# A change to a kernel

A Trainium2 kernel in raw Bass. Each change is traced through the code before it is run; then its result is given, and at the end why.

## The inputs

The reference program's inputs, by name, type and shape:

~~~text
L0_attn_x: float32 [4, 512, 256]
L0_attn_Wqkv: float32 [768, 256]
L0_attn_b_qkv: float32 [768]
L0_attn_Wout: float32 [256, 256]
L0_attn_b_out: float32 [256]
L0_ffn_lut: float32 [16]
L0_ffn_gate_idx: int32 [688, 256]
L0_ffn_up_idx: int32 [688, 256]
L0_ffn_down_idx: int32 [256, 688]
L1_attn_Wq: float32 [256, 256]
L1_attn_Wk: float32 [256, 64]
L1_attn_Wv: float32 [256, 64]
L1_attn_Wproj: float32 [256, 256]
L1_ffn_shared_w1: float32 [2, 256, 176]
L1_ffn_shared_b1: float32 [2, 176]
L1_ffn_shared_w2: float32 [2, 176, 256]
L1_ffn_shared_b2: float32 [2, 256]
L1_ffn_routed_w1: float32 [16, 256, 176]
L1_ffn_routed_b1: float32 [16, 176]
L1_ffn_routed_w2: float32 [16, 176, 256]
L1_ffn_routed_b2: float32 [16, 256]
L1_ffn_centroids: float32 [16, 256]
L1_ffn_bias: float32 [16]
~~~

## The kernel

This version passes the check below. Parts that the changes do not touch are left out, as marked.

~~~python
from contextlib import ExitStack
import numpy as np
import concourse.bass as bass
from concourse import mybir
F32 = mybir.dt.float32
F32R = mybir.dt.float32r
BF16 = mybir.dt.bfloat16
I32 = mybir.dt.int32
ACT = mybir.ActivationFunctionType
ALU = mybir.AluOpType
AX = mybir.AxisListType
P = 128
BATCHES = 4
SEQ = 512
D = 256
DH = D // P
TT = SEQ // P
TILES = BATCHES * TT
EPS = 1e-5
HEADS = 16
HD = D // HEADS
KV = 4
FF = 688
FT = -(-FF // P)
FW = [min(P, FF - P * m) for m in range(FT)]
LUT = 16
NS, NR, EF, TOPK = 2, 16, 176, 4
RT = NR * EF // P
ST = -(-NS * EF // P)
MT = RT + ST
MW = [P] * RT + [min(P, NS * EF - P * m) for m in range(ST)]
# ... lines 32 to 38 stand in the diff
            "ctx", "ctx_hi", "ctx_lo", "o", "x", "bias")
def hi_lo(x):
    u = np.asarray(x, np.float32)
    m, e = np.frexp(u.astype(np.float64))
    hi = np.ldexp(np.round(m * 4096) / 4096, e).astype(np.float32)
    return hi, (u - hi).astype(np.float32)
def constants():
    c = {}
    c["c_ident"] = np.eye(P, dtype=np.float32)
    q = np.arange(P)
# ... lines 49 to 54 left out
    place = np.zeros((P, 4, HEADS // 4, P), np.float32)
# ... lines 56 to 65 left out
    m = np.arange(1, HEADS + 1, dtype=np.float32) * np.float32(8.0 / HEADS)
    slopes = (np.float32(1.0) / np.float32(2.0) ** m).astype(np.float32)
    s_hi, s_lo = hi_lo(slopes * np.float32(4.0))
    qx = np.zeros((P, HEADS), np.float32)
# ... lines 70 to 82 left out
def kernel_program(nc, t, out):
    with ExitStack() as top:
        def sb(ctx, name, shape, dt=F32):
            return ctx.enter_context(nc.sbuf_tensor(name, shape, dt))
        def sem(name):
            return top.enter_context(nc.semaphore(name))
        PS = top.enter_context(nc.psum_tensor("PS", [P, 8, 512], F32))
        X = sb(top, "X", [P, TILES, D])
# ... lines 91 to 117 left out
        def ln_stats_dve(dve, b, g):
            for j in range(TT):
                dve.bn_stats(LST[:, j, :], X[:, bass.ds(b * TT + j, 1), :]).then_inc(ln_stats, 1)
            m_even, v_even, m_odd, v_odd = (LST[:, :, k] for k in (1, 2, 4, 5))
            dve.wait_ge(ln_stats, g * TT + TT)
            dve.tensor_tensor(LTMP[:, 0, :], m_even, m_odd, ALU.subtract).then_inc(ln_parts, 1)
# ... lines 124 to 136 left out
        def ln_norm_dve(dve, b, g, par):
            dve.wait_ge(ln_rstd, g + 1)
            for j in range(TT):
                dve.tensor_scalar(XN[:, par, j, :], X[:, bass.ds(b * TT + j, 1), :], LMEAN[:, j:j + 1],
                                  LRS[:, j:j + 1], ALU.subtract, ALU.mult).then_inc(xn_ready, 1)
        def ln_transpose_pe(pe, g, par, banks):
            pe.wait_ge(xn_ready, g * TT + TT)
            for f in range(DH):
                for j in range(TT):
                    mm = pe.transpose(PS[:, banks[f], j * P:(j + 1) * P],
                                      XN[:, par, j, f * P:(f + 1) * P], IDENT[:])
                mm.then_inc(xt_done, 1)
        def ln_hi_act(act, g, par, banks):
            for f in range(DH):
                act.wait_ge(xt_done, g * DH + f + 1)
                act.activation(XH[:, par, f, :], PS[:, banks[f], :], ACT.Copy).then_inc(xh_ready, 1)
        def ln_lo_dve(dve, g, par, banks):
            for f in range(DH):
                dve.wait_ge(xh_ready, g * DH + f + 1)
                dve.tensor_tensor(XL[:, par, f, :], PS[:, banks[f], :], XH[:, par, f, :].bitcast(F32),
                                  ALU.subtract).then_inc(xl_ready, 1)
        def three_passes(pe, psum, w_hi, w_lo, x_hi, x_lo, start, stop):
            pe.matmul(psum, w_hi, x_hi, start=start, stop=False)
            pe.matmul(psum, w_lo, x_hi, start=False, stop=False)
            return pe.matmul(psum, w_hi, x_lo, start=False, stop=stop)
# ... lines 162 to 164 left out
        ms = {n: sem("m_" + n) for n in (
            "raw0", "raw1", "raw2", "raw3", "w_hi", "w_lo", "const", "bs_sum", "sel", "zero", "ct_hi", "ct_lo",
            "b2_hi", "b2_lo", "logits", "scores", "gate_steps", "g2", "gt", "gt_ready",
            "hid", "gbc", "relu", "h", "hh", "hl", "h_used", "xn_added")}
        a0 = {n: sem("a0_" + n) for n in ATT_SEMS}
        a1 = {n: sem("a1_" + n) for n in ATT_SEMS}
        def start_sync(sp):
            for q in (a0["row"], a1["row"]):
                sp.sem_inc(q, ONE)
            sp.dma_start(IDENT[:], t["c_ident"]).then_inc(ident_in, 16)
        def start_pool(pool):
            for q in (fs["hl"], ms["hl"], a0["ctx_lo"], a1["ctx_lo"]):
                pool.sem_inc(q, ONE)
            pool.memset(MHALF[:], -0.5).then_inc(ready, 1)
            pool.wait_ge(ready, 1)
        def start_dve(dve):
            for q in (x_updated, fs["h"], ms["h"], a0["smax"], a0["x"], a1["smax"], a1["x"]):
                dve.sem_inc(q, ONE)
# ... lines 183 to 185 left out
        def start_pe(pe):
            for q in (y_done, fs["h_used"], ms["h_used"], a0["pv"], a1["pv"]):
                pe.sem_inc(q, ONE)
            pe.wait_ge(ident_in, 16)
        def start_act(act):
            for q in (y_copied, fs["silu"], ms["relu"], a0["exp"], a1["exp"], a0["pv_copied"], a1["pv_copied"]):
                act.sem_inc(q, ONE)
            for b in range(BATCHES):
                act.dma_start(X[:, b * TT:(b + 1) * TT, :],
                              t["L0_attn_x"][b].rearrange("(j p) d -> p j d", p=P)).then_inc(ins, 16)
        def ring(s, n, k, depth):
            return ONE + s * n + max(k - depth + 1, 0)
        def next_batch(i, u):
            return 2 * i + 1 if u == 0 else 2 - 2 * i
        def epilogue_copy_act(act, e, bias):
            act.wait_ge(y_done, ONE + e * DH + 1)
            if bias is None:
                act.activation(YS[:, 0, :], PS[:, 6, :], ACT.Copy).then_inc(y_copied, 1)
            else:
                act.activation(YS[:, 0, :], PS[:, 6, :], ACT.Identity, bias=bias[:, 0:1]).then_inc(y_copied, 1)
        def epilogue_copy_dve(dve, e, bias):
            dve.wait_ge(y_done, ONE + e * DH + 2)
# ... lines 208 to 211 left out
        def epilogue_transpose_pe(pe, e, g, follows=True):
            pe.wait_ge(y_copied, ONE + e * DH + DH)
# ... lines 214 to 221 left out
        def epilogue_add_dve(dve, e, b):
            for jj in range(2):
                dve.wait_ge(yt_done, e * 2 + jj + 1)
                xs = X[:, bass.ds(b * TT + 2 * jj, 2), :]
                dve.scalar_tensor_tensor(out=xs, in0=PS[:, jj, :].rearrange("p (j d) -> p j d", j=2), scalar=0.5,
                                         in1=xs, op0=ALU.mult, op1=ALU.add).then_inc(x_updated, 1)
        def ffn_weights(keep):
            WG = sb(keep, "WGU", [P, 2, 2, DH, FF], F32R)
            WD = sb(keep, "WD", [P, 2, FT, D], F32R)
            with ExitStack() as ctx:
# ... lines 232 to 246 left out
                with nc.Block() as block:
                    @block.sync
                    def _(sp):
                        sp.dma_start(LB[:], t["L0_ffn_lut"].partition_broadcast(P)).then_inc(fs["lut"], 16)
                        start_sync(sp)
                        full = (FT - 1) * P
                        for gu, (name, s_) in enumerate((("L0_ffn_gate_idx", "idx_gate"), ("L0_ffn_up_idx", "idx_up"))):
                            sp.dma_start(IX[:, gu, 0:FT - 1, :],
                                         t[name][0:full, :].rearrange("(o p) d -> p o d", p=P)).then_inc(fs[s_], 16)
                            sp.dma_start(IX[0:FF - full, gu, FT - 1, :], t[name][full:FF, :]).then_inc(fs[s_], 16)
                        sp.dma_start(IXD[:], t["L0_ffn_down_idx"].rearrange("(h p) f -> p h f", p=P)).then_inc(fs["idx_down"], 16)
# ... lines 258 to 280 left out
                    def _(dve):
                        start_dve(dve)
                        for n in range(len(units)):
                            make_masks(dve, n, range(POOL_FROM), fs["masks_dve"])
                            if n == 0:
                                for k in range(LUT):
                                    dve.wait_ge(fs["diag_hi"], k + 1)
                                    dve.scalar_tensor_tensor(out=DHL[:, k, 1, :], in0=IDENT[:], scalar=LB[:, k:k + 1],
                                                             in1=DHL[:, k, 0, :].bitcast(F32), op0=ALU.mult,
                                                             op1=ALU.subtract).then_inc(fs["diag_lo"], 1)
# ... lines 291 to 316 left out
                    def _(act):
# ... lines 318 to 320 left out
                        for k in range(LUT):
                            act.activation(DHL[:, k, 0, :], IDENT[:], ACT.Copy,
                                           scale=LB[:, k:k + 1]).then_inc(fs["diag_hi"], 1)
                        for n in range(len(units)):
                            for i, (cols, w, orows, dst) in enumerate(sums(n)):
                                q = 2 * n + i
                                act.wait_ge(fs["sums"], q + 1)
                                act.activation(dst, PS[0:orows, 2 + q % 4, 0:2 * w].rearrange("p (a n) -> p a n", a=2),
                                               ACT.Copy).then_inc(fs["sums_used"], 1)
# ... lines 330 to 332 left out
        def ffn_phase(phase, occ, WG, WD, e0):
            with ExitStack() as ctx:
# ... lines 335 to 345 left out
                def _(pe):
                    for i, u, b, s, e, g in steps(pe):
# ... lines 348 to 357 left out
                        def down(m):
                            w = FW[m]
                            pe.wait_ge(fs["hl"], ONE + s * FT + m + 1)
# ... lines 361 to 368 left out
                        pe.wait_ge(y_copied, ONE + e * DH)
# ... lines 370 to 373 left out
                        pe.wait_ge(x_updated, ONE + e * 2)
# ... lines 375 to 378 left out
                def _(act):
                    for i, u, b, s, e, g in steps(act):
# ... lines 381 to 385 left out
                        def hi(m):
                            act.wait_ge(fs["h"], ONE + s * FT + m + 1)
                            if m >= 2:
                                act.wait_ge(fs["h_used"], ONE + s * (FT - 1) + m - 1)
                            else:
                                act.wait_ge(y_done, ONE + e * DH)
                            act.activation(HH[0:FW[m], m % 2, :], HF[0:FW[m], m % 2, :], ACT.Copy).then_inc(fs["hh"], 1)
                        for m in range(FT):
                            if m >= 1:
                                hi(m - 1)
                            silu(m)
                        hi(FT - 1)
# ... lines 398 to 400 left out
                def _(dve):
                    for i, u, b, s, e, g in steps(dve):
                        nb = next_batch(i, u)
                        for m in range(FT):
                            w = FW[m]
                            dve.wait_ge(fs["silu"], ONE + s * FT + m + 1)
# ... lines 407 to 418 left out
                def _(pool):
                    for i, u, b, s, e, g in steps(pool):
                        for m in range(FT):
                            w = FW[m]
                            pool.wait_ge(fs["hh"], s * FT + m + 1)
                            pool.tensor_tensor(HL[0:w, m % 2, :], HF[0:w, m % 2, :], HH[0:w, m % 2, :].bitcast(F32),
                                               ALU.subtract).then_inc(fs["hl"], 1)
                            if m == 0:
                                ln_rstd_pool(pool, g + 1)
        def moe_phase(phase, occ, e0):
            with ExitStack() as ctx:
# ... lines 430 to 433 left out
                W = mb("W", [P, MT, 2, DH * P + D], F32R)
# ... lines 435 to 457 left out
                LAST = 4 * len(PHASES) - 1
                CONST = 5 * 16
                @block.sync
                def _(sp):
                    for k in range(MT):
                        if k >= RING:
                            sp.wait_ge(ms["w_lo"], occ * MT + k - RING + 1)
                        sp.dma_start(WRAW[:, k % RING, :], t["m_w"][k]).then_inc(ms[f"raw{k % RING}"], 16)
# ... lines 466 to 469 left out
                def _(act):
                    for dst, name in ((CR, "m_centroids"), (B1, "m_b1"), (B2R, "m_b2"), (BS2, "m_bs2")):
                        act.dma_start(dst[:], t[name]).then_inc(ms["const"], 16)
                    act.dma_start(RB[:], t["L1_ffn_bias"].partition_broadcast(P)).then_inc(ms["const"], 16)
# ... lines 474 to 477 left out
                    def gates_in(r):
                        act.wait_ge(ms["gt"], r + 1)
                        act.activation(GT[:, r % 2, :], PS[:, 1, :], ACT.Copy).then_inc(ms["gt_ready"], 1)
                    def split_hi(k):
                        m = MORDER[k]
                        act.wait_ge(ms[f"raw{k % RING}"], raw_loads(k))
                        act.activation(W[:, m, 0, :], WRAW[:, k % RING, :], ACT.Copy).then_inc(ms["w_hi"], 1)
                    for b, par, s, e, g in STEPS:
# ... lines 486 to 496 left out
                        def hi(k):
                            m, w = MORDER[k], MW[MORDER[k]]
                            if m >= RT:
                                act.wait_ge(ms["relu"], ONE + s * MT + k + 1)
                            else:
                                act.wait_ge(ms["h"], ONE + s * RT + k - ST + 1)
                            if k >= 2:
                                act.wait_ge(ms["h_used"], ring(s, MT - 1, k, 2))
                            else:
                                act.wait_ge(y_done, ONE + e * DH)
                            act.activation(HH[0:w, k % 2, :], HF[0:w, k % 2, :], ACT.Copy).then_inc(ms["hh"], 1)
                        if b == 0:
                            split_hi(0)
                            act.wait_ge(ms["const"], occ * CONST + CONST)
                            act.activation(CT[:, 0, :, :], CR[:], ACT.Copy).then_inc(ms["ct_hi"], 1)
                            split_hi(1)
                            act.activation(B2[:, 0, :], B2R[:], ACT.Copy).then_inc(ms["b2_hi"], 1)
                        for k in range(MT):
# ... lines 515 to 519 left out
                            if k >= 1:
                                hi(k - 1)
                            if k == ST and b == 0:
                                gates_in(s)
                            if k == 13 and g < LAST:
                                ln_hi_act(act, g + 1, 1 - par, (0, 1))
# ... lines 526 to 529 left out
                        hi(MT - 1)
                        epilogue_copy_act(act, e, BS)
                @block.gpsimd
                def _(pool):
                    pool.wait_ge(ms["zero"], 3 * occ + 3)
                    pool.dma_start(SEL[0:2 * NR, :, :].rearrange("p m c -> p (m c)"), t["c_sel"]).then_inc(ms["sel"], 16)
                    for b, par, s, e, g in STEPS:
                        def split_lo(k):
                            m = MORDER[k]
                            pool.wait_ge(ms["w_hi"], occ * MT + k + 1)
                            pool.tensor_tensor(W[:, m, 1, :], WRAW[:, k % RING, :], W[:, m, 0, :].bitcast(F32),
                                               ALU.subtract).then_inc(ms["w_lo"], 1)
# ... lines 542 to 544 left out
                        for k in range(MT):
# ... lines 546 to 549 left out
                            pool.tensor_tensor(HL[0:w, k % 2, :], HF[0:w, k % 2, :], HH[0:w, k % 2, :].bitcast(F32),
                                               ALU.subtract).then_inc(ms["hl"], 1)
# ... lines 552 to 554 left out
                def _(dve):
                    for dst, v in ((SEL[:].bitcast(F32), 0.0), (SC[:, :, NR:], PAD), (G2[:].bitcast(F32), 0.0)):
                        dve.memset(dst, v).then_inc(ms["zero"], 1)
                    dve.wait_ge(ms["ct_hi"], occ + 1)
                    dve.tensor_tensor(CT[:, 1, :, :], CR[:], CT[:, 0, :, :].bitcast(F32), ALU.subtract).then_inc(ms["ct_lo"], 1)
                    dve.wait_ge(ms["const"], CONST * (occ + 1))
                    dve.tensor_tensor(BS[:], BS2[:, 0, :], BS2[:, 1, :], ALU.add).then_inc(ms["bs_sum"], 1)
                    dve.wait_ge(ms["b2_hi"], occ + 1)
                    dve.tensor_tensor(B2[:, 1, :], B2R[:], B2[:, 0, :].bitcast(F32), ALU.subtract).then_inc(ms["b2_lo"], 1)
                    dve.wait_ge(ms["zero"], 3 * occ + 3)
# ... lines 565 to 580 left out
                    def gate_values(r):
# ... lines 582 to 589 left out
                        link(dve.tensor_reduce(GS[:, 0, :], GK[:], AX.X, ALU.add))
# ... lines 591 to 596 left out
                        dve.tensor_tensor(G2[:, :, NR:2 * NR], GK[:], G2[:, :, 0:NR].bitcast(F32),
                                          ALU.subtract).then_inc(ms["g2"], 1)
                    for b, par, s, e, g in STEPS:
# ... lines 600 to 605 left out
                        for r in range(RT):
                            k = ST + r
                            dve.wait_ge(ms["relu"], ONE + s * MT + k + 1)
# ... lines 609 to 612 left out
                            if g < LAST:
                                if r == 2:
                                    ln_stats_dve(dve, (b + 1) % BATCHES, g + 1)
                                if r == 4:
                                    ln_norm_dve(dve, (b + 1) % BATCHES, g + 1, 1 - par)
                                if r == 11:
                                    ln_lo_dve(dve, g + 1, 1 - par, (0, 1))
                            if r == 7:
                                xs = X[:, b * TT:(b + 1) * TT, :]
                                dve.scalar_tensor_tensor(out=xs, in0=XN[:, par, :, :], scalar=0.5, in1=xs,
# ... lines 623 to 632 left out
                def _(pe):
                    for b, par, s, e, g in STEPS:
# ... lines 635 to 639 left out
                        def router(r, par):
                            for j in range(TT):
                                tok = slice(j * P, (j + 1) * P)
                                for f in range(DH):
                                    dst = PS[:, 0, j * NR:(j + 1) * NR]
                                    for n, (x_, c_) in enumerate(((XH, 0), (XL, 0), (XH, 1))):
                                        mm = pe.matmul(dst, x_[:, par, f, tok], CT[:, c_, f, :],
# ... lines 647 to 653 left out
                        def up(k):
                            m, w = MORDER[k], MW[MORDER[k]]
                            if b == 0:
                                pe.wait_ge(ms["w_lo"], occ * MT + k + 1)
                            pe.wait_ge(ms["relu"], ring(s, MT, k, 2))
                            for f in range(DH):
                                cols = slice(f * P, f * P + w)
                                mm = three_passes(pe, PS[0:w, 2 + k % 2, :], W[:, m, 0, cols], W[:, m, 1, cols],
                                                  XH[:, par, f, :], XL[:, par, f, :], f == 0, f == DH - 1)
                            mm.then_inc(ms["hid"], 1)
                        def down(k):
                            m, w = MORDER[k], MW[MORDER[k]]
                            pe.wait_ge(ms["hl"], ONE + s * MT + k + 1)
                            for f in range(DH):
                                cols = slice(DH * P + f * P, DH * P + (f + 1) * P)
                                mm = three_passes(pe, PS[:, 6 + f, :], W[0:w, m, 0, cols], W[0:w, m, 1, cols],
# ... lines 670 to 675 left out
                        for k in range(MT):
                            up(k)
                            if k == 0 and b == 0:
                                pe.wait_ge(ms["ct_lo"], occ + 1)
                                pe.wait_ge(x_updated, ONE + e * 2)
                                router(s, par)
# ... lines 682 to 692 left out
                            if k == 12 and g < LAST:
                                pe.wait_ge(x_updated, ONE + e * 2)
                                ln_transpose_pe(pe, g + 1, 1 - par, (0, 1))
                            if k == 15 and b < BATCHES - 1:
                                pe.wait_ge(xl_ready, (g + 1) * DH + DH)
                                router(s + 1, 1 - par)
                            if k == 20 and b < BATCHES - 1:
                                gates_transposed(s + 1)
                            if k == LAG:
                                pe.wait_ge(y_copied, ONE + e * DH)
# ... lines 703 to 712 left out
        def attn_phase(phase, first_layer):
            A = a0 if first_layer else a1
            TILE_ORDER = (0, 2, 1, 3) if first_layer else (0, 2, 1)
            NI = len(TILE_ORDER)
            NK = 8 if first_layer else 2
            NV = 2 if first_layer else 1
            VH = HEADS if first_layer else KV
            COLS = 3 * D if first_layer else 2 * D + 3 * KV * HD
            QUADS = HEADS // 4
            O0 = DH * COLS
            K0 = 2 * D
            V0 = 2 * D if first_layer else K0 + 2 * KV * HD
            with ExitStack() as ctx:
                def ab(name, shape, dt=F32):
                    return sb(ctx, f"{name}_{phase}", shape, dt)
                W = ab("W", [P, 2, O0 + QUADS * D], F32R)
# ... lines 729 to 734 left out
                QZ = ab("QZ", [P, HEADS, SEQ], F32R)
# ... lines 736 to 739 left out
                NM = ab("NM", [P, TT, HEADS])
                MROW = ab("MROW", [4, 2, SEQ], F32R)
                TRI = [sum(SEQ - P * x for x in range(kt)) for kt in range(TT + 1)]
                PT = ab("PT", [P, 2, 2, TRI[TT]])
                WR = PT[:].rearrange("p a b n -> p (a b n)")[:, 0:O0 + QUADS * D]
# ... lines 745 to 747 left out
                if first_layer:
                    QX = ab("QX", [P, HEADS])
# ... lines 750 to 753 left out
                    COS = ab("COS", [P, SEQ])
                    SIN = ab("SIN", [P, SEQ])
                    RA = ab("RA", [P, 2, SEQ])
                    RB_ = ab("RB", [P, 2, SEQ])
                    RC = ab("RC", [P, 3, SEQ])
                block = ctx.enter_context(nc.Block())
                def steps(eng):
                    with eng.Fori(0, BATCHES // 2) as i:
# ... lines 762 to 768 stand in the diff
                    if k // 2 + 1 < HEADS // 2:
                        core.append(("PLACE", k // 2 + 1))
                    for kk in (k, k + 1):
                        if kk == k + 1 and 0 <= x < 2 * HEADS:
                            core.append(("ST", x))
                        if kk < 4 * HEADS:
                            core.append(("S", kk))
                        if kk >= 17 and (kk - 17) % 16 == 0 and (kk - 17) // 16 < QUADS:
# ... lines 777 to 779 left out
                    if 0 <= x - 2 < 2 * HEADS:
                        core.append(("PV", x - 2))
                    for name, at in (("COPY", 9), ("SUMS", 10), ("SPREAD", 11), ("HI", 12)):
                        if x >= at and (x - at) % 8 == 0 and (x - at) // 8 < QUADS:
                            core.append((name, (x - at) // 8))
                    core += [("OUT", q) for q, at in enumerate((34, 36, 37, 38)) if x == at]
                for name, n in (("PLACE", 8), ("S", 64), ("NMT", 4), ("ST", 32), ("PV", 32), ("COPY", 4),
                                ("SUMS", 4), ("SPREAD", 4), ("HI", 4), ("OUT", 4), ("LN_T", 1)):
                    assert [x for x in core if x[0] == name] == [(name, y) for y in range(n)], name
                def bank7_read(a, event):
                    done = [x for x in core[:core.index(event)] if x[0] in ("NMT", "SUMS", "SPREAD")]
                    if not done:
# ... lines 792 to 797 stand in the diff
                def _(sp):
                    sp.dma_start(WR, t["a0_w" if first_layer else "a1_w"]).then_inc(A["load"], 16)
                    consts = [(PICK[:], t["c_pick"]), (KX[:], t["c_kx"])]
                    if first_layer:
                        consts += [(BQK[:], t["a0_bqk"]), (BVB[:], t["a0_bv"].partition_broadcast(P)),
                                   (BOB[:], t["a0_bo"].partition_broadcast(P)), (QX[:], t["c_qx"])]
                    else:
                        consts += [(COS[:], t["c_cos"]), (SIN[:], t["c_sin"])]
                    for dst, src in consts:
                        sp.dma_start(dst, src).then_inc(A["const"], 16)
# ... lines 808 to 818 stand in the diff
                    pool.dma_start(PLACE[:].rearrange("p a b c -> p (a b c)"), t["c_place"]).then_inc(A["cast"], 16)
                    pool.dma_start(IDB[:], t["c_ident"]).then_inc(A["cast"], 16)
                    pool.dma_start(MKB[:], t["c_mask"]).then_inc(A["cast"], 16)
                    pool.dma_start(MTB[:], t["c_maskT"]).then_inc(A["cast"], 16)
                    if first_layer:
                        pool.wait_ge(A["const"], N_CONST)
                    for i, u, b, a, g in steps(pool):
                        if first_layer:
                            pool.wait_ge(xn_ready, g * TT + TT)
                            xs = X[:, bass.ds(b * TT, TT), :]
                            pool.tensor_tensor(xs, xs, BOB[:].unsqueeze(1).broadcast_to([P, TT, D]),
                                               ALU.add).then_inc(A["bias"], 1)
                        else:
                            for n, tile in enumerate(TILE_ORDER):
                                w = P if tile < 2 else KV * HD
                                pool.wait_ge(A["rope"], 6 * a + 2 * n + 2)
                                pool.tensor_tensor(RC[0:w, tile, :], RA[0:w, n % 2, :], RB_[0:w, n % 2, :],
                                                   ALU.add).then_inc(A["sum"], 1)
                                pool.wait_ge(A["hi"], NI * a + n + 1)
                                pool.tensor_tensor(QKL[0:w, tile, :], RC[0:w, tile, :], QKH[0:w, tile, :].bitcast(F32),
                                                   ALU.subtract).then_inc(A["lo"], 1)
                        for kind, k in core:
                            if kind == "LN_STATS":
                                ln_rstd_pool(pool, g + 1)
                            if kind == "HI":
                                pool.wait_ge(A["ctx_hi"], 4 * a + k + 1)
                                pool.tensor_tensor(QKL[:, k, :], YS[:, k % 2, :], QKH[:, k, :].bitcast(F32),
                                                   ALU.subtract).then_inc(A["ctx_lo"], 1)
                @block.scalar
                def _(act):
                    act.wait_ge(A["load"], 16)
                    act.activation(W[:, 0, :], WR, ACT.Copy).then_inc(A["w_hi"], 1)
                    act.wait_ge(A["const"], N_CONST)
                    for i, u, b, a, g in steps(act):
                        for n, tile in enumerate(TILE_ORDER):
                            if first_layer:
                                act.wait_ge(A["proj"], NI * a + n + 1)
                                act.activation(QKH[:, tile, :], PS[:, n, :], ACT.Identity,
                                               bias=BQK[:, tile:tile + 1]).then_inc(A["hi"], 1)
                            else:
                                w = P if tile < 2 else KV * HD
                                act.wait_ge(A["sum"], NI * a + n + 1)
                                act.activation(QKH[0:w, tile, :], RC[0:w, tile, :], ACT.Copy).then_inc(A["hi"], 1)
                        for kind, k in core:
                            if kind == "PLACE":
                                act.wait_ge(A["place_q"], 8 * a + k + 1)
                                for half in range(2):
                                    rows = slice(64 * half, 64 * half + 64)
                                    z = 2 * k + half
                                    if first_layer:
                                        act.activation(QZ[rows, z, :], PS[rows, 6 + k % 2, :], ACT.Identity,
                                                       bias=QX[rows, z:z + 1]).then_inc(A["qz"], 1)
                                    else:
                                        act.activation(QZ[rows, z, :], PS[rows, 6 + k % 2, :],
# ... lines 873 to 879 stand in the diff
                                n = SEQ - P * kt
                                if kt == 0:
                                    act.wait_ge(A["pv"], ring(a, 8, p, 2))
                                for zi in range(2):
                                    v = 2 * k + zi
                                    act.wait_ge(A["st"], 64 * a + v + 1)
                                    act.activation(PT[:, p % 2, zi, TRI[kt]:TRI[kt] + n], PS[:, 3 + v % 3, 0:n],
                                                   ACT.Exp, scale=0.25).then_inc(A["exp"], 1)
                            if kind == "COPY":
                                act.wait_ge(A["pv"], ONE + 8 * a + 2 * k + 2)
                                act.wait_ge(A["ctx_lo"], ring(a, 4, k, 2))
                                act.activation(YS[:, k % 2, :], PS[:, 6, :], ACT.Copy).then_inc(A["pv_copied"], 1)
                            if kind == "HI":
                                act.wait_ge(A["ctx"], 4 * a + k + 1)
                                act.activation(QKH[:, k, :], YS[:, k % 2, :], ACT.Copy).then_inc(A["ctx_hi"], 1)
                            if kind == "LN_T":
                                ln_hi_act(act, g + 1, 1 - u, (0, 1))
                @block.vector
                def _(dve):
                    dve.memset(QZ[:].bitcast(F32), 0.0).then_inc(A["zero"], 1)
                    dve.memset(V[:, :, :, HD:], 1.0).then_inc(A["zero"], 1)
                    dve.wait_ge(A["w_hi"], 1)
                    dve.tensor_tensor(W[:, 1, :], WR, W[:, 0, :].bitcast(F32), ALU.subtract).then_inc(A["w_lo"], 1)
                    dve.wait_ge(A["const"], N_CONST)
                    for i, u, b, a, g in steps(dve):
                        nb = next_batch(i, u)
                        for n, tile in enumerate(TILE_ORDER):
                            if first_layer:
                                dve.wait_ge(A["hi"], NI * a + n + 1)
                                dve.scalar_tensor_tensor(out=QKL[:, tile, :], in0=PS[:, n, :],
                                                         scalar=BQK[:, tile:tile + 1],
                                                         in1=QKH[:, tile, :].bitcast(F32), op0=ALU.add,
                                                         op1=ALU.subtract).then_inc(A["lo"], 1)
                            else:
                                w = P if tile < 2 else KV * HD
                                dve.wait_ge(A["proj"], NI * a + n + 1)
                                if n == 2:
                                    dve.wait_ge(A["sum"], NI * a + 1)
                                dve.tensor_tensor(RA[0:w, n % 2, :], PS[0:w, 2 * n, :], COS[0:w, :],
                                                  ALU.mult).then_inc(A["rope"], 1)
                                dve.tensor_tensor(RB_[0:w, n % 2, :], PS[0:w, 2 * n + 1, :], SIN[0:w, :],
                                                  ALU.mult).then_inc(A["rope"], 1)
                        for jj in range(NV):
                            dve.wait_ge(A["v"], NV * a + jj + 1)
                            if first_layer:
                                dve.tensor_tensor(V[:, 2 * jj:2 * jj + 2, :, 0:HD],
                                                  PS[:, 4 + jj, :].rearrange("p (j h d) -> p j h d", j=2, h=HEADS),
                                                  BVB[:].rearrange("p (h d) -> p h d", d=HD).unsqueeze(1).broadcast_to([P, 2, HEADS, HD]),
                                                  ALU.add).then_inc(A["v_ready"], 1)
                            else:
                                dve.tensor_copy(V[:, :, :, 0:HD],
                                                PS[:, 6, 0:TT * KV * HD].rearrange("p (j h d) -> p j h d", j=TT, h=KV)).then_inc(A["v_ready"], 1)
                        for kind, k in core:
                            if kind == "PLACE" and k < NK:
                                dve.wait_ge(A["place_k"], NK * a + k + 1)
                                dve.tensor_tensor(KS[:, k, :], PS[:, 4 + k % 2, :], KX[:], ALU.add).then_inc(A["kz"], 1)
# ... lines 936 to 942 stand in the diff
                            if kind == "LN_NORM":
                                ln_norm_dve(dve, nb, g + 1, 1 - u)
                            if kind == "LN_T":
                                ln_lo_dve(dve, g + 1, 1 - u, (0, 1))
                            if kind == "SUMS":
                                dve.wait_ge(A["sums"], 4 * a + k + 1)
                                if k:
                                    dve.wait_ge(A["spread"], 4 * a + k)
# ... lines 951 to 955 left out
                                dve.tensor_tensor(YS[:, k % 2, :], YS[:, k % 2, :], PS[:, 7, :],
                                                  ALU.mult).then_inc(A["ctx"], 1)
                        if first_layer:
                            dve.wait_ge(A["bias"], a + 1)
                        for jj in range(2):
                            dve.wait_ge(A["o"], 2 * a + jj + 1)
                            xs = X[:, bass.ds(b * TT + 2 * jj, 2), :]
                            dve.tensor_tensor(xs, PS[:, 2 + 2 * jj:4 + 2 * jj, 0:D], xs, ALU.add).then_inc(A["x"], 1)
                @block.tensor
                def _(pe):
                    pe.wait_ge(A["w_lo"], 1)
                    pe.wait_ge(A["cast"], 64)
                    pe.wait_ge(A["zero"], 2)
                    pe.wait_ge(A["const"], N_CONST)
                    for i, u, b, a, g in steps(pe):
                        xh, xl = XH[:, u, :, :], XL[:, u, :, :]
                        def w_cols(part, f, c0, n):
                            return W[:, part, f * COLS + c0:f * COLS + c0 + n]
                        def project(dst, c0, n):
                            for f in range(DH):
                                mm = three_passes(pe, dst, w_cols(0, f, c0, n), w_cols(1, f, c0, n), xh[:, f, :],
                                                  xl[:, f, :], f == 0, f == DH - 1)
                            return mm
                        pe.wait_ge(xl_ready, g * DH + DH)
                        pe.wait_ge(A["x"], ONE + 2 * a)
                        for n, tile in enumerate(TILE_ORDER):
                            if first_layer:
                                project(PS[:, n, :], tile * P, P).then_inc(A["proj"], 1)
                            else:
# ... lines 985 to 987 left out
                                mm.then_inc(A["proj"], 1)
                        pe.wait_ge(A["pv_copied"], ONE + 4 * a)
                        w = VH * HD
                        for j in range(TT):
                            tok = slice(j * P, (j + 1) * P)
                            dst = PS[:, 4 + j // 2, (j % 2) * w:(j % 2 + 1) * w] if first_layer else PS[:, 6, j * w:(j + 1) * w]
                            for f in range(DH):
                                mm = three_passes(pe, dst, xh[:, f, tok], xl[:, f, tok], w_cols(0, f, V0, w),
                                                  w_cols(1, f, V0, w), f == 0, f == DH - 1)
                            if not first_layer and j == TT - 1 or first_layer and j % 2:
                                mm.then_inc(A["v"], 1)
                        for kind, k in core:
                            if kind == "PLACE":
                                tl, cc = divmod(k, 4)
                                if cc == 0:
                                    pe.wait_ge(A["lo"], NI * a + (2 if tl == 0 else NI))
                                if k == 0:
                                    pe.wait_ge(A["v_ready"], NV * a + NV)
                                if k >= 2:
                                    pe.wait_ge(A["qz"], 16 * a + 2 * (k - 1))
                                pe.matmul(PS[:, 6 + k % 2, :], PLACE[:, 0, cc, :], QKH[:, tl, :], start=True, stop=False)
                                pe.matmul(PS[:, 6 + k % 2, :], PLACE[:, 1, cc, :], QKL[:, tl, :], start=False,
                                          stop=True).then_inc(A["place_q"], 1)
                                if k < NK:
                                    if k >= 2:
                                        pe.wait_ge(A["kz"], NK * a + k - 1)
                                    r, src = (P, 2 + tl) if first_layer else (KV * HD, 2)
                                    pe.matmul(PS[:, 4 + k % 2, :], PLACE[0:r, 2, cc, :], QKH[0:r, src, :], start=True, stop=False)
                                    pe.matmul(PS[:, 4 + k % 2, :], PLACE[0:r, 3, cc, :], QKL[0:r, src, :], start=False,
                                              stop=True).then_inc(A["place_k"], 1)
                            if kind == "S":
                                z, qt = divmod(k, TT)
                                if qt == 0:
                                    pe.wait_ge(A["qz"], 16 * a + z + 1)
                                    pe.wait_ge(A["kz"], NK * a + kidx(z) + 1)
                                if k == 2:
                                    pe.wait_ge(A["lo"], NI * a + NI)
                                tok = slice(qt * P, (qt + 1) * P)
                                if k >= 3:
                                    pe.wait_ge(A["smax"], ring(a, 64, k, 3))
                                pe.matmul(PS[:, k % 3, 0:P * (qt + 1)], QZ[:, z, tok],
                                          KS[:, kidx(z), 0:P * (qt + 1)], start=True, stop=False)
                                pe.matmul(PS[:, k % 3, tok], IDB[:], MKB[:], start=False, stop=True).then_inc(A["s"], 1)
                            if kind == "NMT":
                                pe.wait_ge(A["smax"], ONE + 64 * a + 16 * (k + 1))
                                pe.wait_ge(*bank7_read(a, (kind, k)))
                                for qt in range(TT):
                                    mm = pe.transpose(PS[0:4, 7, qt * P:(qt + 1) * P], NM[:, qt, 4 * k:4 * k + 4], IDENT[:])
                                mm.then_inc(A["mt"], 1)
                            if kind == "ST":
                                n, kt = divmod(k, TT)
# ... lines 1039 to 1045 stand in the diff
                                        pe.wait_ge(A["exp"], ring(a, 64, v, 3))
                                    pe.matmul(PS[:, 3 + v % 3, 0:SEQ - P * kt], KS[:, kidx(z), kt * P:(kt + 1) * P],
                                              QZ[:, z, kt * P:SEQ], start=True, stop=False)
                                for v in (2 * k, 2 * k + 1):
                                    pe.matmul(PS[:, 3 + v % 3, 0:P], IDB[:], MTB[:], start=False,
                                              stop=True).then_inc(A["st"], 1)
                            if kind == "PV":
                                n, kt = divmod(k, TT)
                                pe.wait_ge(A["exp"], ONE + 64 * a + 2 * k + 2)
                                if k % 8 == 0:
                                    pe.wait_ge(A["pv_copied"], ONE + 4 * a + k // 8)
                                for zi in range(2):
                                    z = 2 * n + zi
                                    vh = z if first_layer else (z // 8) * 2 + z % 2
                                    rows = slice(32 * (z % 4), 32 * (z % 4) + 32)
                                    mm = pe.matmul(PS[rows, 6, kt * P:SEQ], V[:, kt, vh, :],
                                                   PT[:, n % 2, zi, TRI[kt]:TRI[kt + 1]], start=kt == 0,
# ... lines 1063 to 1065 left out
                            if kind == "SUMS":
                                pe.wait_ge(A["pv_copied"], ONE + 4 * a + k + 1)
# ... lines 1068 to 1080 left out
                            if kind == "LN_T":
                                pe.wait_ge(A["smax"], ONE + 64 * a + 64)
                                ln_transpose_pe(pe, g + 1, 1 - u, (0, 1))
                            if kind == "OUT":
                                if k == 0:
                                    pe.wait_ge(A["exp"], ONE + 64 * a + 64)
                                pe.wait_ge(A["ctx_lo"], ONE + 4 * a + k + 1)
                                cols = slice(O0 + k * D, O0 + (k + 1) * D)
                                for j in range(TT):
                                    tok = slice(j * P, (j + 1) * P)
                                    mm = three_passes(pe, PS[:, 2 + j, 0:D], QKH[:, k, tok], QKL[:, k, tok],
                                                      W[:, 0, cols], W[:, 1, cols], k == 0, k == QUADS - 1)
                                    if k == QUADS - 1 and j % 2:
                                        mm.then_inc(A["o"], 1)
        def run(kinds, first_phase, WG=None, WD=None):
            for phase, kind in enumerate(kinds, first_phase):
                seen = PHASES[:phase].count(kind)
                e0 = BATCHES * sum(x in ("ffn", "moe") for x in PHASES[:phase])
                if kind == "ffn":
                    ffn_phase(phase, seen, WG, WD, e0)
                elif kind == "moe":
                    moe_phase(phase, seen, e0)
                else:
                    attn_phase(phase, kind == "attn0")
        lut_phases = max([n + 1 for n, x in enumerate(PHASES) if x == "ffn"], default=0)
# ... lines 1106 to 1126 left out
        with ExitStack() as keep:
            if lut_phases:
                WG, WD = ffn_weights(keep)
                run(PHASES[:lut_phases], 0, WG, WD)
        run(PHASES[lut_phases:], lut_phases)
        with nc.Block() as block:
            @block.sync
            def _(sp):
                for b in range(BATCHES):
                    sp.dma_start(out[b].rearrange("(j p) d -> p j d", p=P),
                                 X[:, b * TT:(b + 1) * TT, :]).then_inc(stored, 16)
                sp.wait_ge(stored, 16 * BATCHES)
# ... lines 1139 to 1143 left out
def layouts(x):
# ... lines 1145 to 1165 left out
    def out_rows(w_out, head):
        rows = np.zeros((4, 4, 2 * HD, D), np.float32)
        for z in range(HEADS):
# ... lines 1169 to 1172 left out
    a["a0_w"] = np.concatenate([qkv_columns(x["L0_attn_Wqkv"].T), out_rows(x["L0_attn_Wout"].T, lambda z: z)], 1)
# ... lines 1174 to 1179 left out
    a["a1_w"] = np.concatenate([qkv_columns(w), out_rows(x["L1_attn_Wproj"],
# ... lines 1181 to 1197 left out
~~~

## The check

Each version is built for the chip and then run in the instruction-level simulator with its race detector on. The run must end, and the outputs must be finite and agree with the reference within bounds. A version can fail by a data race, a semaphore race, a deadlock, NaN or inf, wrong values, a read of memory that it has not written, or a refusal by the build. The simulator fills memory that was never written with NaN and refuses most reads of bytes that still belong to an earlier tile.

## Change 1, to the kernel above

~~~diff
--- before.py
+++ after.py
@@ -32,7 +32,7 @@
 MORDER = list(range(RT, MT)) + list(range(RT))
 PAD = -1.0e30
 ONE = 1
-PHASES = ["ffn", "attn0", "ffn", "moe", "attn1", "moe"]
+PHASES = ["attn1"]
 ATT_SEMS = ("load", "w_hi", "w_lo", "const", "cast", "zero", "proj", "rope", "sum", "hi", "lo", "v", "v_ready",
             "place_q", "qz", "place_k", "kz", "s", "smax", "mt", "mrow", "row", "st", "exp", "pv", "pv_copied",
             "sums", "recip", "recip_wide", "spread",
@@ -762,7 +762,7 @@
                         for u in range(2):
                             b = 2 * i + u
                             yield i, u, b, b, 4 * phase + b
-                LEAD = 24
+                LEAD = 36
                 core = [("PLACE", 0)]
                 for k in range(0, 2 * (4 * QUADS * 2 + 8) + LEAD, 2):
                     x = (k - LEAD) // 2
@@ -792,6 +792,8 @@
                         return A["qz"], 16 * a + 16
                     kind, k = done[-1]
                     return A[{"NMT": "mrow", "SUMS": "recip", "SPREAD": "ctx"}[kind]], 4 * a + k + 1
+                def nm_column(z):
+                    return 4 * (z // 4) + 2 * (z % 2) + z % 4 // 2
                 def kidx(z):
                     return z // 2 if first_layer else z // 8
                 @block.sync
@@ -808,11 +810,10 @@
                     for i, u, b, a, g in steps(sp):
                         for y in range(QUADS):
                             sp.wait_ge(A["mrow"], 4 * a + y + 1)
-                            for zi in range(4):
-                                z = 4 * y + zi
-                                row = 64 * (z % 2) + 50
-                                sp.dma_start(QZ[row:row + 1, z, :].bitcast(F32),
-                                             MROW[zi:zi + 1, y % 2, :].bitcast(F32)).then_inc(A["row"], 16)
+                            for par in range(2):
+                                row = 64 * par + 50
+                                sp.dma_start(QZ[row:row + 1, 4 * y + par:4 * y + par + 3:2, :].bitcast(F32),
+                                             MROW[2 * par:2 * par + 2, y % 2, :].bitcast(F32)).then_inc(A["row"], 16)
                 N_CONST = 16 * (6 if first_layer else 4)
                 @block.gpsimd
                 def _(pool):
@@ -873,7 +874,7 @@
                                                        ACT.Copy).then_inc(A["qz"], 1)
                             if kind == "NMT":
                                 act.wait_ge(A["mt"], 4 * a + k + 1)
-                                act.wait_ge(A["row"], ONE + 256 * a + 64 * max(k - 1, 0))
+                                act.wait_ge(A["row"], ONE + 128 * a + 32 * max(k - 1, 0))
                                 act.activation(MROW[:, k % 2, :], PS[0:4, 7, :], ACT.Copy).then_inc(A["mrow"], 1)
                             if kind == "ST":
                                 p, kt = divmod(k, TT)
@@ -936,7 +937,7 @@
                             if kind == "S":
                                 z, qt = divmod(k, TT)
                                 dve.wait_ge(A["s"], 64 * a + k + 1)
-                                dve.tensor_reduce(NM[:, qt, z:z + 1], PS[:, k % 3, 0:P * (qt + 1)], AX.X, ALU.max,
+                                dve.tensor_reduce(NM[:, qt, nm_column(z):nm_column(z) + 1], PS[:, k % 3, 0:P * (qt + 1)], AX.X, ALU.max,
                                                   negate=True).then_inc(A["smax"], 1)
                             if kind == "LN_STATS":
                                 ln_stats_dve(dve, nb, g + 1)
@@ -1039,7 +1040,7 @@
                                 if k == 0:
                                     pe.wait_ge(A["kz"], NK * a + NK)
                                 if k % 8 == 0:
-                                    pe.wait_ge(A["row"], ONE + 256 * a + 64 * (k // 8 + 1))
+                                    pe.wait_ge(A["row"], ONE + 128 * a + 32 * (k // 8 + 1))
                                 for zi in range(2):
                                     z, v = 2 * n + zi, 2 * k + zi
                                     if v >= 3:
~~~

### Trace

1. The hunks in order.
- `PHASES = ["attn1"]`: only the second attention runs, as phase 0.
- `LEAD = 24` becomes 36: this shifts ST, PV, COPY, SUMS, SPREAD, HI and OUT in `core` against S and NMT.
- `nm_column(z)` is new: a column permutation inside each group of four heads of NM.
- Sync queue: four one-row DMAs per quad become two two-row DMAs (MROW to QZ rows 50 and 114, semaphore `row`).
- ACT NMT wait: 256/64 becomes 128/32.
- DVE S: the NM column becomes `nm_column(z)`.
- PE ST wait: 256/64 becomes 128/32.

2. PHASES. `lut_phases = max([...], default=0)` is 0, so `ffn_weights` is skipped and `run(PHASES[0:], 0)` calls `attn_phase(0, False)`. Then g = b and a = b, both 0 to 3. The start hooks must come from the setup lines before `with ExitStack() as keep`, which are left out. `max(..., default=0)` plainly provides for a list without an ffn. Whether the reference follows the list is not visible. The printed lines show no fault here.

3. Permutation. For z = 0, 1, 2, 3, `4 * (z // 4) + 2 * (z % 2) + z % 4 // 2` gives 0, 2, 1, 3. For z = 13 it gives 12 + 2 + 0 = 14, and for z = 15 it gives 12 + 2 + 1 = 15. The map is a bijection inside each quad, so the transpose of `NM[:, qt, 4 * k:4 * k + 4]` still reads only columns of its own four heads. These are covered by `smax >= ONE + 64 * a + 16 * (k + 1)`. MROW rows become z0, z2, z1, z3.

4. DMA contents. For par = 0, the target is QZ row 50, heads 4y and 4y+2, and the source is MROW rows 0:2, which hold z0 and z2. For par = 1, the target is row 114, heads 4y+1 and 4y+3, and the source is rows 2:4, which hold z1 and z3. For y = 3, par = 1 the slice is 13:16:2, in bounds for 16 heads. Both sides have 1024 fp32 elements. The target steps heads along the free dimension of one partition, and the source steps partitions only in dim 0, which is what the Trainium skill's DMA page asks for. The shapes are [1, 2, 512] and [2, 512]. Whether the builder balances the unit dimension is not shown, so no finding rests on it.

5. Counts. Each quad now adds 2 × 16 = 32, and a batch adds 128. With the initial `sem_inc(q, ONE)`, the PE at ST k = 0, 8, 16, 24 of a = 0 waits for 33, 65, 97, 129. At a = 3 the last wait is 1 + 384 + 128 = 513, which equals the total. ACT at NMT k = 0, 1, 2, 3 waits for 1, 1, 33, 65. The totals agree, so no wait is out of reach. The question left is whether each value identifies its own DMAs.

6. Schedule before the change. NMT q is appended at kk = 17 + 16q, so in the trips k = 16, 32, 48, 64. ST x is appended at k = LEAD + 2x. With LEAD = 24, ST 0, 8, 16, 24 sit at k = 24, 40, 56, 72. The PE order was therefore NMT0, ST0 with its `row` wait, NMT1, ST8 with its wait, NMT2, and so on. Quad 1's DMAs need `mrow` 2, which needs `mt` 2, which the PE issues only after its ST0 wait has passed. At each wait, only the DMAs of the awaited quad could still be outstanding.

7. Schedule after the change. With LEAD = 36, ST 0, 8, 16, 24 sit at k = 36, 52, 68, 84. The order is NMT0 (16), NMT1 (32), ST0 (36), NMT2 (48), ST8 (52), NMT3 (64), ST16 (68), ST24 (84). Each of the first three waits now follows the next quad's NMT. Does something else hold quad 1's DMAs until quad 0's have landed?
- PE NMT1 waits for `smax` and for `bank7_read`. The last bank 7 user is NMT0, so the wait is `mrow >= 4 * a + 1`, not `row`.
- ACT NMT1 waits for `mt` and for `row >= ONE + 128 * a + 32 * max(0, 0)`, which is only the previous batch.
- The sync queue has just `sp.wait_ge(A["mrow"], 4 * a + y + 1)` before issuing and no wait on `row`.
So at y = 1 it may issue two more DMAs while the two of y = 0 are in flight.

8. Consequence at ST0, a = 0. `row` starts at 1, and up to four DMAs, 64 increments, may be outstanding. The PE waits for 33. The Trainium skill's DMA page says a DMA's increments come from engines finishing independently, that completion is not FIFO per issuing engine, and that two DMAs in flight on one semaphore can let a wait pass before the earlier has landed. Thus 33 can be reached with increments of quad 1 while part of QZ[50 or 114, 0..3] is still being written. The ST matmul then reads `QZ[:, z, kt * P:SEQ]`, with nothing else ordering that read after the DMA. The issue order of the sync queue does not close this.

9. The same at the other waits. ST8 waits for 65 after NMT2, and ST16 for 97 after NMT3, each with two or more quads possibly outstanding. ACT's NMT2 wait for 33, which guards `MROW[:, 0, :]`, used to be backed by the PE having passed the wait for quad 1. Now it too can be met by quad 1's increments, so MROW could be overwritten while quad 0's DMA reads it. ST24 waits for the full 129 and is unambiguous.

10. Remaining effects of LEAD. The loop ends at k = 114, x = 39, so OUT at 38 is still produced. SUMS0 and SPREAD0 fall at k = 56 and 58, between NMT2 and NMT3. `bank7_read` for NMT3 then picks SPREAD0, that is `ctx >= 4 * a + 1`, incremented by DVE after its last bank 7 read. QKH is overwritten by HI from k = 60, long after the last PLACE at k = 12. The SUMS and LN placement lines are partly left out. No cycle appears: the `row` waits need only earlier NMTs.

11. Weighing. The halved counts and the permutation are consistent. The larger LEAD removed the interleaving that made each `row` wait refer to one quad, and this holds on every schedule as a missing order. The expected first report is a wait on `row` that increments of two quads' DMAs can meet. The resulting unordered QZ read is its data-race face, ranked second. A reference that ignores the shortened phase list would give wrong values, but only after the race report.

Verdict before the run: it fails with a semaphore race (chance of passing: 9 in 100).

### Result

The version failed with a semaphore race.

~~~text
SemaphoreRace: PE (I-2307) waits for semaphore $218 a1_row >= 33, which can be met by SP (I-169) (incremented it to 17), SP (I-170) (incremented it to 33) and also by SP (I-174) (incremented it to 49), SP (I-175) (incremented it to 65): on hardware the wait may pass after either.
~~~

## Trying a fix

Steps 7 to 9 found this: the wait on `a1_row` for 33 counts I-169 and I-170, yet I-174 and I-175 of the next quad may also raise it. One added wait on SP per quad restores that order for PE and ACT alike and keeps `LEAD = 36`.

~~~diff
--- before.py
+++ after.py
@@ -811,4 +811,5 @@
                         for y in range(QUADS):
                             sp.wait_ge(A["mrow"], 4 * a + y + 1)
+                            sp.wait_ge(A["row"], ONE + 128 * a + 32 * y)
                             for par in range(2):
                                 row = 64 * par + 50
~~~

Before quad y, SP waits for all 32 increments of each earlier quad, so later increments follow the counted ones at every `row` wait. At a = 0, y = 0 the target is 1, which `start_sync` supplies; at a = 3, y = 3 it is 481, below 513. SP waits only on its own earlier DMAs, so no cycle arises. The shortened `PHASES` and the left-out LN placement may still hide a second fault, though the printed waits give no sign of one. Chance of passing: 88 in 100.

The patched version gave wrong values.

~~~text
output 0 (4, 512, 256): relative error 7.932e-01 (under 2e-2 is asked for); farthest at (1, 500, 66): -2.074345111846924 for -12.331644058227539
~~~

### A second try, on top of the first

The semaphore race is gone, so the first patch closed it, and a fault that it hid now shows. The message puts -2.07 against -12.33 at (1, 500, 66), with relative error 0.793 over the whole output. `PHASES = ["attn1"]` makes `lut_phases` 0, so `run` performs one attention on X as loaded from `L0_attn_x`. The three feed-forward phases and `attn0` never add their share. `nm_column` and the paired DMAs agree, and a shared shift per query would cancel in the softmax, so they hardly explain such a distance. Likely, as the reference is not printed, it still computes all six phases, the possibility that steps 2 and 11 left open. A repair has to run them; the shortened list is itself the fault, so that one line returns.

~~~diff
--- before.py
+++ after.py
@@ -33,5 +33,5 @@
 PAD = -1.0e30
 ONE = 1
-PHASES = ["attn1"]
+PHASES = ["ffn", "attn0", "ffn", "moe", "attn1", "moe"]
 ATT_SEMS = ("load", "w_hi", "w_lo", "const", "cast", "zero", "proj", "rope", "sum", "hi", "lo", "v", "v_ready",
             "place_q", "qz", "place_k", "kz", "s", "smax", "mt", "mrow", "row", "st", "exp", "pv", "pv_copied",
~~~

With six phases the kernel again computes the whole model, while `LEAD = 36`, `nm_column`, the paired DMAs and the SP wait stay. The new risk is `attn0`, which now meets those lines for the first time: its counts of 128 per batch on `a0_row` match, and its eight key placements end at k = 12, before ST0 at k = 36. If the reference follows the list, the distance has another origin and wrong values remain. Chance of passing: 80 in 100.

The patched version passed the check.

The pass bears out both patches together: the SP wait cures the race by letting no two quads' row DMAs be in flight together. Separate semaphores for alternate quads would be another way. The run of `attn1` alone is given up. That the reference computes six phases remains a guess, as the reference is not printed; left-out lines may also hide a wrong start without `ffn`. The second try says "three feed-forward phases", but the full `PHASES` lists four: two `ffn` and two `moe`. The patched version was not run on a chip.

## Why change 1 failed

The Trainium skill's DMA page gives the rule: a DMA's engines finish independently, so with two DMAs in flight on one semaphore a wait can pass before the earlier has landed. Before the change the PE passed each quad's `row` wait ahead of the next quad's NMT, which kept the next quad's DMAs from starting. With `LEAD = 36` that NMT comes before each of the first three waits.

By that page a chip could be harmed too (not run): the ST matmul could read a stale row of QZ.

The second fault has a plainer rule: a kernel has to compute what its reference computes, and of the two lists run only that of all six phases agreed with it.

The trace in hindsight. Steps 6 to 8 decided the race and hold. Step 9's second exposure, ACT's guard on `MROW[:, 0, :]`, is not in the report. The added SP wait closes it as well, since no later quad's increments can then fill that count.

Step 2 found no fault in the printed lines for `PHASES`, and step 11 named the reference as a risk that would show only after the race. It showed in that order. Whether the reference alone explains it rests on left-out lines.

The doubt in step 4 about the two-row DMAs is settled as far as the simulator goes: they stay in the patched version, and its outputs are within bounds. That is weak evidence on the order of the rows, as a moderate error in a shift common to all keys of a query largely cancels in the softmax.

To carry over. When a change moves a consumer's wait later in a software pipeline, list which DMAs on that semaphore can already be in flight at the wait. A cumulative count identifies its DMAs only if every later increment on the semaphore is ordered after the wait or after the increments that it counts. When a change also shortens what the kernel computes, ask whether the reference follows.
